# Run-time skipping of the expert tiles beyond the real count on the tensor engine, with a flag row added to the tile table

A Trainium2 kernel in raw Bass, reviewed for correctness before it was run.

## The reference

~~~python
import numpy as np
import jax
import jax.numpy as jnp
def _softmax(x, axis=-1):
    return jax.nn.softmax(x, axis=axis)
def _gelu(x):
    return jax.nn.gelu(x, approximate=True)
def _silu(x):
    return jax.nn.silu(x)
def _sigmoid(x):
    return jax.nn.sigmoid(x)
def _layernorm(x, axis=-1, eps=1e-05):
    m = jnp.mean(x, axis=axis, keepdims=True)
    v = jnp.var(x, axis=axis, keepdims=True)
    return (x - m) / jnp.sqrt(v + eps)
def _scatter_add(tgt, idx, src, axis=0):
    return tgt.at[idx].add(src)
def _segment_sum(src, seg, n):
    return jax.ops.segment_sum(src, seg, n)
kernel_name = 'mk_pixart_resid_d1_seqx_r4_b0005e'
def setup_inputs(seed: int=0):
    np.random.seed(seed)
    _w = jnp.asarray
    def _rec_inputs():
        import jax
        import jax.numpy as jnp
        _rk = jax.random.key(seed)
        x = -0.0002928 + 1 * jax.random.normal(jax.random.fold_in(_rk, 1), (16, 128, 512), jnp.float32)
        _lenS = 128 - jax.random.randint(jax.random.fold_in(_rk, 7), (16,), 0, max(1, 128 // 4) + 1, jnp.int32)
        _lenS2 = 128 - jax.random.randint(jax.random.fold_in(_rk, 8), (16,), 0, max(1, 128 // 4) + 1, jnp.int32)
        _ctx_2048P = jax.random.normal(jax.random.fold_in(_rk, 11), (16, 16, 512), jnp.float32)
        _ctx_2048c = jax.random.dirichlet(jax.random.fold_in(_rk, 511), 0.3 * jnp.ones((16,), jnp.float32), (16, 128))
        _ctx_2048t = jnp.einsum('bsk,bkd->bsd', _ctx_2048c, _ctx_2048P)
        _ctx_2048t = _ctx_2048t * jax.lax.rsqrt(jnp.mean(jnp.square(_ctx_2048t)) + 1e-12) * 0.953939
        ctx_2048 = -1.39393e-06 + 0.999914 * (_ctx_2048t + 0.3 * jax.random.normal(jax.random.fold_in(_rk, 611), (16, 128, 512), jnp.float32))
        itok_B_779_1933 = jax.random.randint(jax.random.fold_in(_rk, 12), (16,), 779, 1934, jnp.int32)
        return (x, ctx_2048, itok_B_779_1933)
    x, ctx_2048, itok_B_779_1933 = _rec_inputs()
    def _L0_xcond_setup():
        import jax, jax.numpy as jnp
        import numpy as np
        NUM_HEADS = 8
        HEAD_DIM = 64
        AVG_K_LENGTH = 20
        SCALE = 1.0 / (HEAD_DIM ** 0.5 * float(np.log(AVG_K_LENGTH)))
        key = jax.random.key(seed)
        k1, k2, k3, k4 = jax.random.split(key, 4)
        B, HD, LQ, LK = (4, NUM_HEADS * HEAD_DIM, 512, 512)
        q = jax.random.normal(k1, (B, HD, LQ), dtype=jnp.float32)
        k = jax.random.normal(k2, (B, HD, LK), dtype=jnp.float32)
        v = jax.random.normal(k3, (B, HD, LK), dtype=jnp.float32)
        k_length = jax.random.randint(k4, (B,), 128, LK + 1, dtype=jnp.int32)
        return {'q': q, 'k': k, 'v': v, 'k_length': k_length}
    _L0_xcond_all = _L0_xcond_setup()
    _L0_xcond_in = {k: v for k, v in _L0_xcond_all.items() if k in ()}
    del _L0_xcond_all
    def _L0_ffn_setup():
        import jax, jax.numpy as jnp
        import numpy as np
        NUM_ACT = 2
        key = jax.random.key(seed)
        k1, k2, k3, k4, k5 = jax.random.split(key, 5)
        B, S, D, I, E = (4, 128, 512, 1024, 8)
        x = jax.random.normal(k1, (B, S, D), dtype=jnp.float32)
        gate_w = jax.random.normal(k2, (E, D), dtype=jnp.float32) * 0.02
        w1 = jax.random.normal(k3, (E, I, D), dtype=jnp.float32) * 0.02
        w2 = jax.random.normal(k4, (E, D, I), dtype=jnp.float32) * 0.02
        w3 = jax.random.normal(k5, (E, I, D), dtype=jnp.float32) * 0.02
        return {'x': x, 'gate_w': gate_w, 'w1': w1, 'w2': w2, 'w3': w3}
    _L0_ffn_all = _L0_ffn_setup()
    _L0_ffn_in = {k: v for k, v in _L0_ffn_all.items() if k in ('gate_w', 'w1', 'w2', 'w3')}
    del _L0_ffn_all
    return {'x': x, 'ctx_2048': ctx_2048, 'itok_B_779_1933': itok_B_779_1933, 'L0_ffn_gate_w': _L0_ffn_in['gate_w'], 'L0_ffn_w1': _L0_ffn_in['w1'], 'L0_ffn_w2': _L0_ffn_in['w2'], 'L0_ffn_w3': _L0_ffn_in['w3']}
def reference(x, ctx_2048, itok_B_779_1933, L0_ffn_gate_w, L0_ffn_w1, L0_ffn_w2, L0_ffn_w3):
    import jax
    import jax.numpy as jnp
    def _L0_xcond_ref(q, k, v, k_length):
        import jax, jax.numpy as jnp
        import numpy as np
        NUM_HEADS = 8
        HEAD_DIM = 64
        AVG_K_LENGTH = 20
        SCALE = 1.0 / (HEAD_DIM ** 0.5 * float(np.log(AVG_K_LENGTH)))
        b, hd, lq = q.shape
        lk = k.shape[-1]
        d = hd // NUM_HEADS
        qh = q.reshape(b, NUM_HEADS, d, lq)
        kh = k.reshape(b, NUM_HEADS, d, lk)
        vh = v.reshape(b, NUM_HEADS, d, lk)
        s = SCALE * jnp.log(k_length.astype(jnp.float32))[:, None, None, None]
        attn = jnp.einsum('bhdq,bhdk->bhqk', qh, kh)
        attn = jax.nn.softmax(s * attn, axis=-1)
        out = jnp.einsum('bhqk,bhdk->bhdq', attn, vh)
        return out.reshape(b, hd, lq)
    def _L0_ffn_ref(x, gate_w, w1, w2, w3):
        import jax, jax.numpy as jnp
        import numpy as np
        NUM_ACT = 2
        B, S, D = x.shape
        xt = x.reshape(-1, D)
        scores = jnp.einsum('ti,ei->te', xt, gate_w)
        probs = jax.nn.softmax(scores, axis=-1)
        expert_weights, expert_indices = jax.lax.top_k(probs, NUM_ACT)
        expert_weights = expert_weights / expert_weights.sum(axis=-1, keepdims=True)
        x1 = jax.nn.silu(jnp.einsum('ti,eoi->teo', xt, w1))
        x3 = jnp.einsum('ti,eoi->teo', xt, w3)
        expert_outs_all = jnp.einsum('teo,eio->tei', x1 * x3, w2)
        sel = jnp.take_along_axis(expert_outs_all, expert_indices[:, :, None], axis=1)
        out = jnp.einsum('tai,ta->ti', sel, expert_weights)
        return out.reshape(B, S, D)
    x = x + _L0_xcond_ref(_layernorm(x, axis=-1), ctx_2048, ctx_2048, itok_B_779_1933)
    x = x + _L0_ffn_ref(_layernorm(x, axis=-1), L0_ffn_gate_w, L0_ffn_w1, L0_ffn_w2, L0_ffn_w3)
    return x
_drawn_inputs = setup_inputs
def setup_inputs(seed=0):
    import zlib
    import numpy as np
    out = dict(_drawn_inputs(seed))
    spreads = {}
    factors = {}
    for name, (base, spread) in spreads.items():
        noise = np.random.default_rng([zlib.crc32(name.encode()), seed]).standard_normal(out[name].shape)
        drawn = base * np.exp(spread * noise) if base else spread * noise
        out[name] = jnp.asarray(drawn.astype(out[name].dtype))
    for name, factor in factors.items():
        out[name] = (out[name] * factor).astype(out[name].dtype)
    return out
~~~

## The kernel before

This version passed the check below.

Parts that the change does not touch are left out, as marked.

~~~python
from contextlib import ExitStack
import numpy as np
import concourse.bass as bass
from concourse import mybir
ALU = mybir.AluOpType
ACT = mybir.ActivationFunctionType
F32 = mybir.dt.float32
BF16 = mybir.dt.bfloat16
I32 = mybir.dt.int32
U32 = mybir.dt.uint32
AX_X = mybir.AxisListType.X
P = 128
LOOP_FIRST, LOOP_LAST = 2, 6
LEAD = 4
ENGINE_STEPS = {"prep": 14, "z": 4, "route_a": 6, "route_b": 5}
class Batch:
    def __init__(self, pair, parity, low, high):
        self.pair, self.parity = pair, parity
        self.low, self.high = low, high
    @property
    def n(self):
        return self.pair * 2 + self.parity
    def plus(self, k):
        p = self.parity + k
        return Batch(self.pair + p // 2, p % 2, self.low + k, self.high + k)
    def within(self, first, last):
        inside = first <= self.low and self.high <= last
        assert inside or self.high < first or self.low > last
        return inside
class Steps:
    def __init__(self, wait, sem, index, each):
        self.wait, self.sem, self.index, self.each, self.done = wait, sem, index, each, 0
    def step(self, instruction):
        self.done += 1
        instruction.then_inc(self.sem, 1)
        self.wait(self.sem, self.index * self.each + self.done)
    def end(self):
        assert self.done == self.each, (self.done, self.each)
def build(nc, x, ctx_kv, lengths, wpack, gate_t, out):
    B, HD, L = x.shape
    LK = ctx_kv.shape[2]
    H = 8
    DH = HD // H
    E, _, WLEN = wpack.shape
    D = L
    I = WLEN // (3 * D // P)
    KD, KI = D // P, I // P
    assert WLEN == KD * I * 2 + KI * D and HD == P and L == LK == 512
    SCALE = 1.0 / (64 ** 0.5 * float(np.log(20)))
    EPS = 1e-5
    TOK = B * P
    REG = TOK + P
    T = (2 * TOK + E * (P - 1)) // P
    CH = 1024
    NCH = WLEN // CH
    KROWS, MROW = 6 * DH, 6 * DH
    pd = nc.dram_tensor("parts_dram", [B, 2, P, 6, L], BF16, kind="Internal").ap()
    zs = nc.dram_tensor("slots_dram", [E * REG, D], F32, kind="Internal").ap()
    ys = nc.dram_tensor("expert_out_dram", [T * P, D], F32, kind="Internal").ap()
    sums_dram = nc.dram_tensor("sums_dram", [B, H, L], F32, kind="Internal").ap()
    recips_dram = nc.dram_tensor("recips_dram", [B, H, L], F32, kind="Internal").ap()
    maxima_dram = nc.dram_tensor("maxima_dram", [B, 2, H * L], BF16, kind="Internal").ap()
    with ExitStack() as cx:
        def sb(name, shape, dt):
            return cx.enter_context(nc.sbuf_tensor(name, shape, dt))
        def pb(name, shape, dt=F32):
            return cx.enter_context(nc.psum_tensor(name, shape, dt))
        def sem(name):
            return cx.enter_context(nc.semaphore(name))
        xres = sb("xres", [P, B, L], F32)
        W = sb("W", [P, 2 * 2 * WLEN], BF16)
        stage = sb("stage", [P, 2, CH], F32)
        ident = sb("ident", [P, P], F32)
        numbers = sb("numbers", [P, E], F32)
        first_rows = sb("first_rows", [P, E], F32)
        scores2 = sb("scores2", [P, B, 2], F32)
        experts2 = sb("experts2", [P, B, 2], F32)
        rows = sb("rows", [P, B, 2], F32)
        half = 2 * WLEN
        probs = W[:, half:half + 16384].bitcast(F32).rearrange("p (b j k q) -> p b j k q", b=2, j=4, k=2)
        ks = W[:, half + 16384:half + 24576].rearrange("p (b h k) -> p b h k", b=2, h=H)
        U = sb("U", [P, 11264], F32)
# ... lines 83 to 96 left out
        selb = sb("selb", [8, P], F32)
        r8 = sb("r8", [8, L], F32)
        den = sb("den", [P, 32], F32)
        rden = sb("rden", [P, 32], F32)
        nm = sb("nm", [P, 2, P], F32)
        mrow = sb("mrow", [32, 2, P], BF16)
        len_i = sb("len_i", [P, B], I32)
        len_f = sb("len_f", [P, B], F32)
        sb_col = sb("sb_col", [P, B], F32)
        st1 = sb("st1", [P, 6], F32)
        mv1 = sb("mv1", [P, 2, 2], F32)
        st2 = sb("st2", [P, 6], F32)
        mv2 = sb("mv2", [P, 2], F32)
        mhalf = sb("mhalf", [P, 1], F32)
        zero = sb("zero", [P, 1], F32)
        psc = sb("psc", [P, 4], F32)
        zsc = sb("zsc", [P, 4], F32)
        gw = sb("gw", [P, KD, E], F32)
        sorted8 = sb("sorted8", [P, E], F32)
        order8 = sb("order8", [P, E], U32)
        masks = sb("masks", [P, 2, E], F32)
        place = sb("place", [P, 3, E], F32)
        maskb = sb("maskb", [P, E], BF16)
        mask_sum = sb("mask_sum", [P, E], BF16)
        ltri = sb("ltri", [P, P], BF16)
        onesb = sb("onesb", [P, P], BF16)
        idx = sb("idx", [P, 2, 2], I32)
        tio_i = sb("tio_i", [P, T], I32)
        tio = sb("tio", [P, 2, T], F32)
        upto = sb("upto", [P, E, E], F32)
        tab = sb("tab", [P, 3, T], I32)
        etab = sb("etab", [P, 2, E], I32)
        fidx = sb("fidx", [P, B, 2], I32)
        gexp = sb("gexp", [P, B], F32)
        gate = sb("gate", [P, 2, B], F32)
        small = U[:, 8192:9216]
        t3 = U[:, 7168:7168 + T * (E - 1)].rearrange("p (t e) -> p t e", e=E - 1)
        c3 = U[:, 7680:7680 + 2 * B * E].rearrange("p (n e) -> p n e", e=E)
        k3 = U[:, 7936:7936 + E * B].rearrange("p (e k) -> p e k", k=B)
        tiles, cum, tbase, base, delta, zero_rows, total = (small[:, n * E:(n + 1) * E] for n in range(7))
        expt, row_t = small[:, 128:128 + T], small[:, 192:192 + T]
        at_base = small[:, 256:256 + 2 * B]
        xrow = U[:, 0:1024].rearrange("p (b d) -> p b d", b=2)
        xT = U[:, 1024:2048].bitcast(BF16).rearrange("p (b s k t) -> p b s k t", b=2, s=2, k=KD)
        act_g = U[:, 2048:3072]
        hbuf = U[:, 3072:4096]
        hT = U[:, 4096:6144].bitcast(BF16).rearrange("p (b s k t) -> p b s k t", b=2, s=2, k=KI)
        yb = U[:, 6144:7168].rearrange("p (b d) -> p b d", b=2)
        gb = U[:, 7168:11264].rearrange("p (b a d) -> p b a d", b=4, a=2)
        sc = [pb(f"scores{i}", [P, 512]) for i in range(2)]
        p1 = [pb(f"rows{i}", [P, 1024]) for i in range(2)]
        ob = pb("heads_out", [P, 512])
        misc = pb("misc", [P, 512])
        up = [[p1[0][:, 0:512], p1[1][:, 0:512]], [p1[0][:, 512:1024], p1[1][:, 512:1024]]]
        hTp = [sc[0], sc[1]]
        names = """setup numbered consts rows_set gate_in len_in ln_ready sb_ready chain table_chain prep_steps z_steps
            route_a_steps route_b_steps pd_out sums_out rec_out m_out den_in rec_in m_in cv_in p1_ready p1_used scores_ready
            exp_done pv_done og_ready vt_ps vt_ready u_ready us_ready r_ready t_ready x1_ready x1_kept zt_ps zt_ready
            gate_ready gate_used mask_ready rank_ready rank_used idx_ready rec_ready st1_steps
            st2_steps st1_ready st2_ready prep_done z_ready mt_ready m_steps m_ready chunk_steps w_ready
            tab_ready zero_out tiles_done xt_ps xt_hi xt_lo up_ready silu_done h_ready ht_ps ht_hi ht_lo
            yb_ready pool_held dve_held sp_held gexp_ready gate_w_ready comb_steps comb_done out_done attn_done routed cnt_ready zero_ready""".split()
        S = {n: sem(n) for n in names}
# ... lines 160 to 162 left out
        w_in = [sem(f"w_in{i}") for i in range(2)]
        xrow_in = [sem(f"xrow_in{i}") for i in range(2)]
        y_out = [sem(f"y_out{i}") for i in range(2)]
        g_in = [sem(f"g_in{i}") for i in range(4)]
        def slots(engine, body):
            for b in range(-3, 2 * LOOP_FIRST):
                body(Batch(b // 2, b % 2, b, b))
            with engine.Fori(LOOP_FIRST, LOOP_LAST) as i:
                for par in range(2):
                    body(Batch(i, par, 2 * LOOP_FIRST + par, 2 * LOOP_LAST - 2 + par))
            for b in range(2 * LOOP_LAST, B + 2):
                body(Batch(b // 2, b % 2, b, b))
        N_CONST = 10
        block = cx.enter_context(nc.Block())
        @block.sync
        def _(sp):
# ... lines 179 to 193 left out
            def slot(b):
# ... lines 195 to 227 left out
                if ahead2:
                    sp.wait_ge(S["pd_out"], b.n * 96 + 288)
                    sp.nop().then_inc(S["sp_held"], 1)
                    if b.within(0, B - 1):
                        sp.wait_ge(S["scores_ready"], b.n * 32 + 16)
                    reload(pbt, 0)
                if behind:
                    sp.wait_ge(S["rec_out"], b.n * 16)
                    sp.nop().then_inc(S["sp_held"], 1)
                    if b.within(2, B):
                        sp.wait_ge(S["r_ready"], b.n - 1)
# ... lines 239 to 255 left out
            for e in range(E):
                r = sp.value_load(etab[0:1, 0, e:e + 1], min_val=0, max_val=E * REG - P)
                sp.dma_start(zs[bass.ds(r, P), :], cv[:, :]).then_inc(S["zero_out"], 16)
            sp.wait_ge(S["zero_out"], 16 * E)
# ... lines 260 to 262 left out
            def load_tile(t, par):
                r = sp.value_load(tab[0:1, 0, bass.ds(t, 1)], min_val=0, max_val=E * REG - P)
                sp.dma_start(xrow[:, par, :], zs[bass.ds(r, P), :]).then_inc(xrow_in[par], 16)
            def store_tile(t, par):
                sp.wait_ge(S["yb_ready"], t + 1)
                sp.dma_start(ys[bass.ds(t * P, P), :], yb[:, par, :]).then_inc(y_out[par], 16)
            load_tile(0, 0)
            load_tile(1, 1)
            with sp.Fori(0, (T - 3) // 2) as i:
                for par in range(2):
                    sp.wait_ge(S["xt_ps"], i * 2 + par + 1)
                    load_tile(i * 2 + par + 2, par)
                    store_tile(i * 2 + par, par)
            sp.wait_ge(S["xt_ps"], T - 2)
            load_tile(T - 1, 0)
            store_tile(T - 3, 0)
            store_tile(T - 2, 1)
            store_tile(T - 1, 0)
            with sp.Fori(0, B) as b:
                sp.wait_ge(S["comb_done"], b + 1)
                sp.dma_start(out[bass.ds(b, 1)].rearrange("o p d -> p o d"), xres[:, bass.ds(b, 1), :]) \
# ... lines 284 to 286 left out
        def _(pool):
            g = nc.gpsimd
            def hold(semaphore, value):
                pool.wait_ge(semaphore, value)
                g.nop().then_inc(S["pool_held"], 1)
            k = S["setup"]
            g.memset(ident[:, :], 0.0).then_inc(k, 1)
            g.memset(selu[:, :, :], 0.0).then_inc(k, 1)
            g.memset(selb[:, :], 0.0).then_inc(k, 1)
            g.memset(ltri[:, :], 1.0).then_inc(k, 1)
            g.memset(vt, 0.0).then_inc(k, 1)
            hold(k, 5)
            c = S["consts"]
            g.affine_select(out=ident[:, :], in_=ident[:, :], compare_op=ALU.not_equal, fill=1.0, base=0,
                            pattern=[[-1, P]], channel_multiplier=1).then_inc(c, 1)
            for gr in range(2):
                v = selu[:, gr, :].rearrange("p (h d) -> p h d", h=H)
                g.affine_select(out=v, in_=v, compare_op=ALU.not_equal, fill=1.0, base=128 * gr,
                                pattern=[[-32, H], [-1, DH]], channel_multiplier=1).then_inc(c, 1)
            v = selb[:, :].rearrange("p (h d) -> p h d", h=H)
            g.affine_select(out=v, in_=v, compare_op=ALU.not_equal, fill=1.0, base=0,
                            pattern=[[-1, H], [0, DH]], channel_multiplier=1).then_inc(c, 1)
            g.affine_select(out=ltri[:, :], in_=ltri[:, :], compare_op=ALU.is_gt, fill=0.0, base=0,
                            pattern=[[1, P]], channel_multiplier=-1).then_inc(c, 1)
            g.memset(onesb[:, :], 1.0).then_inc(c, 1)
            g.memset(vt[:, :, :, :, DH:DH + 1], 1.0).then_inc(c, 1)
            g.memset(nm[:, :, :], 0.0).then_inc(c, 1)
            g.memset(mhalf[:, :], -0.5).then_inc(c, 1)
            g.memset(zero[:, :], 0.0).then_inc(c, 1)
            g.iota(tio_i[:, :], pattern=[[1, T]], base=0, channel_multiplier=0).then_inc(S["numbered"], 1)
            hold(c, N_CONST)
            def high_low(steps, dst_hi, dst_lo, src, tmp=None, moving=False):
                if moving:
                    steps.step(g.tensor_tensor(dst_hi, src, zero[:, :].to_broadcast(src.shape), ALU.add))
                else:
                    steps.step(g.tensor_scalar(dst_hi, src, 1.0, 0.0, ALU.mult, ALU.add))
                steps.step(g.tensor_tensor(tmp if tmp is not None else dst_lo, src, dst_hi, ALU.subtract))
            def split_chunk(dst_half, col, n, n_pair, par, moving=False):
                steps = Steps(hold, S["chunk_steps"], n, 2)
                hold(w_in[par], n_pair * 16 + 16)
                base = dst_half * half
                high_low(steps, W[:, bass.ds(col + base, CH)], W[:, bass.ds(col + (base + WLEN), CH)],
                         stage[:, par, :], moving=moving)
                steps.end()
            def slot(b):
                pbt = b.plus(2)
                if pbt.within(0, B - 1):
                    st = Steps(hold, S["prep_steps"], pbt.n, ENGINE_STEPS["prep"])
                    hold(S["st1_ready"], b.n + 3)
                    if pbt.within(0, 0):
                        hold(S["sb_ready"], 1)
                    if pbt.within(2, B - 1):
                        hold(S["pd_out"], b.n * 96 + 96)
                    mean, var = mv1[:, pbt.parity, 0:1], mv1[:, pbt.parity, 1:2]
                    st.step(g.tensor_scalar(psc[:, 0:1], var, EPS, 1.0, ALU.add, ALU.mult))
                    st.step(g.tensor_tensor(psc[:, 1:2], psc[:, 0:1], mhalf[:, :], ALU.pow))
                    st.step(g.tensor_tensor(psc[:, 2:3], psc[:, 1:2], sb_col[:, bass.ds(pbt.n, 1)], ALU.mult))
                    st.step(g.tensor_scalar(psc[:, 3:4], mean, -1.0, 0.0, ALU.mult, ALU.add))
                    st.step(g.tensor_tensor(norm[:, :], xres[:, bass.ds(pbt.n, 1), :].rearrange("p o q -> p (o q)"),
                                            psc[:, 3:4].to_broadcast([P, L]), ALU.add))
                    st.step(g.tensor_scalar(norm[:, :], norm[:, :], psc[:, 2:3], 0.0, ALU.mult, ALU.add))
                    pt = parts[:, pbt.parity]
                    for c0, src in ((0, norm[:, :]), (3, cin[:, pbt.parity, :])):
                        high_low(st, pt[:, c0, :], None, src, rest[:, :])
                        high_low(st, pt[:, c0 + 1, :], pt[:, c0 + 2, :], rest[:, :])
                    st.end()
                    g.nop().then_inc(S["prep_done"], 1)
                if b.within(1, 1):
                    for n in range(2):
                        pool.dma_start(stage[:, n, :], wpack[0, :, n * CH:(n + 1) * CH]).then_inc(w_in[n], 16)
                if b.within(2, 1 + NCH):
                    n = b.n - 2
                    split_chunk(0, n * CH, n, b.pair - 1, b.parity, moving=True)
                    if b.within(2, NCH - 1):
                        pool.dma_start(stage[:, b.parity, :], wpack[0, :, bass.ds((n + 2) * CH, CH)]) \
                            .then_inc(w_in[b.parity], 16)
                    if b.within(1 + NCH, 1 + NCH):
                        g.nop().then_inc(S["w_ready"], 1)
                pv2 = b.plus(-2)
                if pv2.within(0, B - 1):
                    hold(S["idx_ready"], b.n - 1)
                    for a in range(2):
                        pool.indirect_dma_start(
                            out=zs[:, :], out_offset=bass.IndirectOffsetOnAxis(ap=idx[:, b.parity, a:a + 1], axis=0),
                            in_=z[:, b.parity, :], in_offset=None).then_inc(slots_out[b.parity], 16)
                pv = b.plus(-1)
                if pv.within(0, B - 1):
# ... lines 374 to 376 left out
                    xr = xres[:, bass.ds(pv.n, 1), :].rearrange("p o q -> p (o q)")
                    g.tensor_tensor(x1[:, :], xr, tb[:, :], ALU.add).then_inc(S["x1_ready"], 1)
                    hold(S["st2_ready"], b.n)
                    st = Steps(hold, S["z_steps"], pv.n, ENGINE_STEPS["z"])
# ... lines 381 to 387 left out
                    st.end()
                    g.nop().then_inc(S["z_ready"], 1)
            slots(pool, slot)
            def expert(e, e_par, n0):
# ... lines 392 to 394 left out
                for ch in range(NCH):
                    split_chunk(e_par, ch * CH, n0 + ch, (n0 + ch - ch % 2) // 2 if isinstance(n0, int)
                                else e * (NCH // 2) + ch // 2, ch % 2)
                    if ch + 2 < NCH:
                        pool.dma_start(stage[:, ch % 2, :], wpack[bass.ds(e, 1), :, (ch + 2) * CH:(ch + 3) * CH]
                                       .rearrange("o p c -> p (o c)")).then_inc(w_in[ch % 2], 16)
                g.nop().then_inc(S["w_ready"], 1)
            hold(S["attn_done"], 1)
            expert(1, 1, NCH)
# ... lines 404 to 423 left out
        def _(act):
# ... lines 425 to 481 left out
            def x_high(t, par):
                act.wait_ge(S["xt_ps"], t + 1)
                s.activation(xT[:, par, 0], misc[:, :].rearrange("p (k t) -> p k t", k=KD), ACT.Copy) \
                    .then_inc(S["xt_hi"], 1)
            def tile(t, par, first=False, last=False):
                if not first:
                    act.wait_ge(S["h_ready"], t * 2)
                for n in range(2):
                    act.wait_ge(S["up_ready"], t * 2 + n + 1)
                    s.activation(act_g[:, n * 512:(n + 1) * 512], up[n][0], ACT.Silu).then_inc(S["silu_done"], 1)
                if not last:
                    x_high(t + 1, 1 - par)
                act.wait_ge(S["ht_ps"], t + 1)
                for n in range(2):
                    s.activation(hT[:, par, 0, 4 * n:4 * n + 4, :], hTp[n][:, :].rearrange("p (k t) -> p k t", k=4),
# ... lines 497 to 505 left out
        def _(dve):
            v = nc.vector
            dve.wait_ge(S["ln_ready"], 2)
            v.tensor_scalar(sb_col[:, :], sb_col[:, :], SCALE, None, ALU.mult).then_inc(S["sb_ready"], 1)
            dve.wait_ge(S["consts"], N_CONST)
            st = Steps(dve.wait_ge, S["table_chain"], 0, 5)
            dve.wait_ge(S["numbered"], 1)
            st.step(v.tensor_copy(tio[:, 0, :], tio_i[:, :]))
            st.step(v.tensor_copy(numbers[:, :], tio_i[:, 0:E]))
# ... lines 515 to 526 left out
            def slot(b):
                nb, pv, pv2, ahead2 = b.plus(1), b.plus(-1), b.plus(-2), b.plus(2)
                def maxima(ks_):
                    for i in ks_:
# ... lines 531 to 537 left out
                        v.tensor_reduce(nm[:, bb.parity, 2 * k:2 * k + 2],
                                        p1[k % 2][:, :].rearrange("p (c k) -> p c k", c=2), AX_X, ALU.max,
                                        negate=True).then_inc(S["p1_used"], 1)
                routes = pv2.within(0, B - 1)
                maxima(range(0, 2))
                if routes:
                    a_steps = Steps(dve.wait_ge, S["route_a_steps"], pv2.n, ENGINE_STEPS["route_a"])
                    dve.wait_ge(S["gate_ready"], b.n - 1)
                    two = experts2[:, bass.ds(pv2.n, 1), :].rearrange("p o a -> p (o a)")
                    v.nop().then_inc(S["dve_held"], 1)
                    a_steps.step(v.max(sorted8[:, :], misc[:, 0:E]))
                    v.nop().then_inc(S["dve_held"], 1)
                    a_steps.step(v.max_index(order8[:, :], sorted8[:, :], misc[:, 0:E]))
                    v.nop().then_inc(S["gate_used"], 1)
                maxima(range(2, 3))
                if routes:
# ... lines 554 to 559 left out
                    a_steps.end()
                    v.nop().then_inc(S["mask_ready"], 1)
                maxima(range(3, 7))
                if pv.within(0, B - 1):
# ... lines 564 to 567 left out
                if routes:
                    b_steps = Steps(dve.wait_ge, S["route_b_steps"], pv2.n, ENGINE_STEPS["route_b"])
                    dve.wait_ge(S["rank_ready"], b.n - 1)
                    b_steps.step(v.tensor_tensor(place[:, 2, :], misc[:, 0:E], first_rows[:, :], ALU.add))
                    v.nop().then_inc(S["rank_used"], 1)
                    b_steps.step(v.tensor_tensor(mask_sum[:, :], mask_sum[:, :], maskb[:, :], ALU.add))
                    b_steps.step(v.tensor_tensor(place[:, 0:2, :], masks[:, :, :],
                                                 place[:, 2, :].unsqueeze(1).to_broadcast([P, 2, E]), ALU.mult))
                if routes:
                    row = rows[:, bass.ds(pv2.n, 1), :].rearrange("p o a -> p (o a)")
                    b_steps.step(v.tensor_reduce(row, place[:, 0:2, :], AX_X, ALU.add))
                    if b.within(4, B + 1):
                        dve.wait_ge(slots_out[pv2.parity], pv2.pair * 32)
                    v.nop().then_inc(S["dve_held"], 1)
                    b_steps.step(v.tensor_copy(idx[:, b.parity, :], row))
                    b_steps.end()
                    v.nop().then_inc(S["idx_ready"], 1)
                maxima(range(7, 10))
                lb = b.plus(3)
                if lb.within(0, B - 1):
# ... lines 588 to 594 left out
                    dve.wait_ge(S["st1_steps"], b.n + 4)
                    v.nop().then_inc(S["dve_held"], 1)
                    v.bn_aggr(mv1[:, lb.parity, :], st1[:, :]).then_inc(S["st1_ready"], 1)
                if b.within(-2, -2):
# ... lines 599 to 615 left out
                if pv.within(0, B - 1):
# ... lines 617 to 620 left out
                        .then_inc(S["st2_steps"], 1)
                    dve.wait_ge(S["st2_steps"], b.n)
                    if pv.within(1, B - 1):
                        dve.wait_ge(S["z_ready"], b.n - 1)
                    v.nop().then_inc(S["dve_held"], 1)
                    v.bn_aggr(mv2[:, :], st2[:, :]).then_inc(S["st2_ready"], 1)
                maxima(range(14, 16))
            slots(dve, slot)
            st = Steps(dve.wait_ge, S["table_chain"], 1, 5)
            link = st.step
            dve.wait_ge(S["pv_done"], 4 * B)
            link(v.tensor_tensor(gexp[:, :].unsqueeze(2), scores2[:, :, 1:2], scores2[:, :, 0:1], ALU.subtract))
            v.nop().then_inc(S["routed"], 1)
            link(v.memset(cv[:, :], 0.0))
            link(v.tensor_tensor(c3, numbers[:, :].unsqueeze(1).to_broadcast([P, 2 * B, E]),
                                 experts2[:, :, :].rearrange("p b a -> p (b a)").unsqueeze(2).to_broadcast([P, 2 * B, E]), ALU.is_equal))
            dve.wait_ge(S["cnt_ready"], 1)
            cnt = misc[:, 0:E]
            link(v.tensor_tensor(zero_rows, cnt, first_rows[:, :], ALU.add))
            link(v.tensor_copy(etab[:, 0, :], zero_rows))
            v.nop().then_inc(S["zero_ready"], 1)
            link(v.tensor_tensor(k3, cnt.unsqueeze(2).to_broadcast([P, E, B]),
                                 tio[:, 1, 0:B].unsqueeze(1).to_broadcast([P, E, B]), ALU.is_gt))
            link(v.tensor_reduce(tiles, k3, AX_X, ALU.add))
            link(v.tensor_tensor(upto[:, :, :], upto[:, :, :], tiles.unsqueeze(1).to_broadcast([P, E, E]), ALU.mult))
            link(v.tensor_reduce(cum, upto[:, :, :], AX_X, ALU.add))
            link(v.tensor_scalar(etab[:, 1, :], cum, 1.0, None, ALU.add))
            link(v.tensor_tensor(t3, tio[:, 0, :].unsqueeze(2).to_broadcast([P, T, E - 1]),
                                 cum[:, 0:E - 1].unsqueeze(1).to_broadcast([P, T, E - 1]), ALU.is_ge))
            link(v.tensor_reduce(expt, t3, AX_X, ALU.add))
            link(v.tensor_scalar(tab[:, 2, :], expt, 1.0, None, ALU.add))
            link(v.tensor_copy(tab[:, 1, :], expt))
            link(v.tensor_scalar(tab[:, 1, :], tab[:, 1, :], 1, None, ALU.bitwise_and))
            link(v.tensor_scalar(delta, tiles, -float(P), float(REG), ALU.mult, ALU.add))
            link(v.tensor_tensor(t3, t3, delta[:, 0:E - 1].unsqueeze(1).to_broadcast([P, T, E - 1]), ALU.mult))
            link(v.tensor_reduce(row_t, t3, AX_X, ALU.add))
            link(v.tensor_tensor(row_t, row_t, tio[:, 1, :], ALU.add))
            link(v.tensor_scalar(tab[:, 0, :], row_t, zero_rows[:, E - 1:E], None, ALU.min))
            v.nop().then_inc(S["tab_ready"], 1)
            link(v.tensor_tensor(tbase, cum, tiles, ALU.subtract))
            link(v.scalar_tensor_tensor(base, tbase, -float(P), first_rows[:, :], ALU.mult, ALU.add))
            link(v.tensor_tensor(c3, c3, base.unsqueeze(1).to_broadcast([P, 2 * B, E]), ALU.mult))
            link(v.tensor_reduce(at_base, c3, AX_X, ALU.add))
            link(v.tensor_tensor(fidx[:, :, :], rows[:, :, :], at_base.rearrange("p (b a) -> p b a", a=2), ALU.subtract))
            dve.wait_ge(S["gexp_ready"], 1)
            link(v.tensor_scalar(gate[:, 1, :], gexp[:, :], 1.0, None, ALU.add))
            link(v.reciprocal(gate[:, 0, :], gate[:, 1, :]))
            link(v.tensor_tensor(gate[:, 1, :], gexp[:, :], gate[:, 0, :], ALU.mult))
            def x_low(t, par):
                dve.wait_ge(S["xt_hi"], t + 1)
                v.tensor_tensor(xT[:, par, 1], misc[:, :].rearrange("p (k t) -> p k t", k=KD), xT[:, par, 0],
                                ALU.subtract).then_inc(S["xt_lo"], 1)
            def take_y(t, par, early=False):
                dve.wait_ge(S["tiles_done"], t + 2)
                if not early:
                    dve.wait_ge(y_out[par], (t - par) * 8)
                v.tensor_copy(yb[:, par, :], ob[:, :]).then_inc(S["yb_ready"], 1)
            def tile(t, par, first=False, last=False, early=False):
                if not first:
                    dve.wait_ge(S["ht_ps"], t)
                for n in range(2):
                    dve.wait_ge(S["silu_done"], t * 2 + n + 1)
                    v.tensor_tensor(hbuf[:, n * 512:(n + 1) * 512], up[n][1], act_g[:, n * 512:(n + 1) * 512],
                                    ALU.mult).then_inc(S["h_ready"], 1)
                if not last:
                    x_low(t + 1, 1 - par)
                if not first:
                    take_y(t - 1, 1 - par, early)
                for n in range(2):
# ... lines 690 to 692 left out
            x_low(0, 0)
            tile(0, 0, first=True)
            tile(1, 1, early=True)
            tile(2, 0, early=True)
            with dve.Fori(1, (T - 3) // 2) as i:
                tile(i * 2 + 1, 1)
                tile(i * 2 + 2, 0)
            tile(T - 2, 1)
            tile(T - 1, 0, last=True)
            take_y(T - 1, 0)
            v.nop().then_inc(S["comb_steps"], 1)
            with dve.Fori(0, B // 4) as i:
                for r in range(4):
                    b = i * 4 + r
                    dve.wait_ge(g_in[r], i * 32 + 32)
                    xr = xres[:, bass.ds(b, 1), :].rearrange("p o q -> p (o q)")
                    v.scalar_tensor_tensor(xr, gb[:, r, 0, :], gate[:, 0, bass.ds(b, 1)], xr, ALU.mult, ALU.add) \
                        .then_inc(S["comb_steps"], 1)
                    dve.wait_ge(S["comb_steps"], b + 2)
                    v.scalar_tensor_tensor(xr, gb[:, r, 1, :], gate[:, 1, bass.ds(b, 1)], xr, ALU.mult, ALU.add) \
                        .then_inc(S["comb_done"], 1)
        @block.tensor
        def _(pe):
# ... lines 716 to 719 left out
            def slot(b):
# ... lines 721 to 738 left out
                def score(w, u):
# ... lines 740 to 745 left out
                    m.matmul(sc[u % 2][:, :], ks[:, b.parity, h, kc * P:(kc + 1) * P], qs[:, b.parity, h, :],
                             start=True, stop=True).then_inc(S["scores_ready"], 1)
                def values(bb, w, kk):
                    if kk == 0:
# ... lines 750 to 762 left out
                for w in range(4):
                    for u in range(8):
# ... lines 765 to 804 left out
                        if (w, u) == (2, 7) and behind:
                            pe.wait_ge(S["rec_in"], b.n * 16)
                            if reader:
                                pe.wait_ge(*reader)
                            m.matmul(misc[:, :], selb[:, :], r8[:, :], start=True, stop=True).then_inc(S["r_ready"], 1)
                            reader = (S["t_ready"], b.n)
                        if (w, u) == (3, 0) and ahead:
# ... lines 812 to 824 left out
            pe.wait_ge(S["og_ready"], 2 * B)
            m.nop().then_inc(S["attn_done"], 1)
            pe.wait_ge(S["rank_used"], B)
            pe.wait_ge(S["route_b_steps"], ENGINE_STEPS["route_b"] * B)
            m.matmul(misc[:, 0:E], onesb[:, :], mask_sum[:, :], start=True, stop=True).then_inc(S["cnt_ready"], 1)
            pe.wait_ge(S["tab_ready"], 1)
            m.nop().then_inc(S["tiles_done"], 1)
            def x_tile(t, par, first=False):
                pe.wait_ge(xrow_in[par], (t - par) * 8 + 16)
                if not first:
                    pe.wait_ge(S["xt_lo"], t)
                for k in range(KD):
                    ins = m.transpose(misc[:, k * P:(k + 1) * P], xrow[:, par, k * P:(k + 1) * P], ident[:, :])
                ins.then_inc(S["xt_ps"], 1)
            def split_products(bank, stat, w_off, n_chunks, stride, col):
                for k in range(n_chunks):
# ... lines 841 to 845 left out
            def half_of(t):
                e = pe.value_load(tab[0:1, 1, bass.ds(t, 1)], min_val=0, max_val=1)
                return e * half
            def up_tile(t, par, first=False):
                ready = pe.value_load(tab[0:1, 2, bass.ds(t, 1)], min_val=1, max_val=E)
                off = half_of(t)
                pe.wait_ge(S["w_ready"], ready)
                pe.wait_ge(S["xt_lo"], t + 1)
                for n in range(2):
                    if not first:
                        pe.wait_ge(S["h_ready"], t * 2 - 1 + n)
                    for wn in range(2):
                        ins = split_products(up[n][wn], xT[:, par], off, KD, I, wn * KD * I + n * 512)
                    ins.then_inc(S["up_ready"], 1)
            def down_tile(t, par, first=False):
                off = half_of(t)
                pe.wait_ge(S["ht_lo"], t * 2 + 2)
                if not first:
                    pe.wait_ge(S["yb_ready"], t)
                ins = split_products(ob[:, :], hT[:, par], off, KI, D, 2 * KD * I)
                ins.then_inc(S["tiles_done"], 1)
            def h_tile(t, par, first=False):
                pe.wait_ge(S["h_ready"], t * 2 + 2)
                if not first:
                    pe.wait_ge(S["ht_lo"], t * 2)
                for k in range(KI):
                    ins = m.transpose(hTp[k // 4][:, (k % 4) * P:(k % 4 + 1) * P], hbuf[:, k * P:(k + 1) * P], ident[:, :])
                ins.then_inc(S["ht_ps"], 1)
            def tile(t, par, last=False, second=False):
                up_tile(t, par)
                if not last:
                    x_tile(t + 1, 1 - par)
                down_tile(t - 1, 1 - par, first=second)
                h_tile(t, par)
            x_tile(0, 0, first=True)
            up_tile(0, 0, first=True)
            x_tile(1, 1)
            h_tile(0, 0, first=True)
            tile(1, 1, second=True)
            tile(2, 0)
            with pe.Fori(1, (T - 3) // 2) as i:
                tile(i * 2 + 1, 1)
                tile(i * 2 + 2, 0)
            tile(T - 2, 1)
            tile(T - 1, 0, last=True)
            down_tile(T - 1, 0)
def kernel(x, ctx_2048, itok_B_779_1933, L0_ffn_gate_w, L0_ffn_w1, L0_ffn_w2, L0_ffn_w3):
    import concourse.bacc as _bacc
    from concourse.bass_utils import run_bass_kernel_spmd as _run
    def chunked(w):
        w = np.asarray(w)
        e, o, i = w.shape
        return w.transpose(0, 2, 1).reshape(e, i // P, P, o).transpose(0, 2, 1, 3).reshape(e, P, i // P * o)
    arrays = {
        "x_dram": np.ascontiguousarray(x),
        "ctx_dram": np.ascontiguousarray(ctx_2048),
        "lengths_dram": np.ascontiguousarray(itok_B_779_1933),
        "wpack_dram": np.ascontiguousarray(np.concatenate(
            [chunked(L0_ffn_w1), chunked(L0_ffn_w3), chunked(L0_ffn_w2)], axis=2)),
        "gate_dram": np.ascontiguousarray(np.asarray(L0_ffn_gate_w).T),
    }
    nc = _bacc.Bacc("TRN2", target_bir_lowering=False, num_devices=1)
    args = [nc.dram_tensor(n, a.shape, mybir.dt.from_np(a.dtype), kind="ExternalInput").ap() for n, a in arrays.items()]
    out = nc.dram_tensor("out_dram", arrays["x_dram"].shape, F32, kind="ExternalOutput").ap()
    build(nc, *args, out)
    r = _run(nc, [arrays], core_ids=[0])
    return r.results[0]["out_dram"]
~~~

## The change

The expert phase is unrolled for the worst case of T = 39 row tiles, but the routing fills only between 32 and 39 of them. The change adds a fourth row to `tab` that says for each step whether the tensor engine still has work. From step 33 on, the tensor engine branches on that flag. A skipped step does no matmuls and only raises the semaphores that the other engines count, so their loops keep their fixed trip counts.

~~~diff
--- before.py
+++ after.py
@@ -50,8 +50,9 @@
     EPS = 1e-5
     TOK = B * P
     REG = TOK + P
     T = (2 * TOK + E * (P - 1)) // P
+    SURE = 2 * TOK // P
     CH = 1024
     NCH = WLEN // CH
     KROWS, MROW = 6 * DH, 6 * DH
     pd = nc.dram_tensor("parts_dram", [B, 2, P, 6, L], BF16, kind="Internal").ap()
@@ -120,12 +121,12 @@
         mask_sum = sb("mask_sum", [P, E], BF16)
         ltri = sb("ltri", [P, P], BF16)
         onesb = sb("onesb", [P, P], BF16)
         idx = sb("idx", [P, 2, 2], I32)
-        tio_i = sb("tio_i", [P, T], I32)
-        tio = sb("tio", [P, 2, T], F32)
+        tio_i = sb("tio_i", [P, T + 1], I32)
+        tio = sb("tio", [P, 2, T + 1], F32)
         upto = sb("upto", [P, E, E], F32)
-        tab = sb("tab", [P, 3, T], I32)
+        tab = sb("tab", [P, 4, T + 1], I32)
         etab = sb("etab", [P, 2, E], I32)
         fidx = sb("fidx", [P, B, 2], I32)
         gexp = sb("gexp", [P, B], F32)
         gate = sb("gate", [P, 2, B], F32)
@@ -312,9 +313,9 @@
             g.memset(vt[:, :, :, :, DH:DH + 1], 1.0).then_inc(c, 1)
             g.memset(nm[:, :, :], 0.0).then_inc(c, 1)
             g.memset(mhalf[:, :], -0.5).then_inc(c, 1)
             g.memset(zero[:, :], 0.0).then_inc(c, 1)
-            g.iota(tio_i[:, :], pattern=[[1, T]], base=0, channel_multiplier=0).then_inc(S["numbered"], 1)
+            g.iota(tio_i[:, :], pattern=[[1, T + 1]], base=0, channel_multiplier=0).then_inc(S["numbered"], 1)
             hold(c, N_CONST)
             def high_low(steps, dst_hi, dst_lo, src, tmp=None, moving=False):
                 if moving:
                     steps.step(g.tensor_tensor(dst_hi, src, zero[:, :].to_broadcast(src.shape), ALU.add))
@@ -644,19 +645,20 @@
             link(v.tensor_reduce(tiles, k3, AX_X, ALU.add))
             link(v.tensor_tensor(upto[:, :, :], upto[:, :, :], tiles.unsqueeze(1).to_broadcast([P, E, E]), ALU.mult))
             link(v.tensor_reduce(cum, upto[:, :, :], AX_X, ALU.add))
             link(v.tensor_scalar(etab[:, 1, :], cum, 1.0, None, ALU.add))
-            link(v.tensor_tensor(t3, tio[:, 0, :].unsqueeze(2).to_broadcast([P, T, E - 1]),
+            link(v.tensor_tensor(t3, tio[:, 0, 0:T].unsqueeze(2).to_broadcast([P, T, E - 1]),
                                  cum[:, 0:E - 1].unsqueeze(1).to_broadcast([P, T, E - 1]), ALU.is_ge))
             link(v.tensor_reduce(expt, t3, AX_X, ALU.add))
-            link(v.tensor_scalar(tab[:, 2, :], expt, 1.0, None, ALU.add))
-            link(v.tensor_copy(tab[:, 1, :], expt))
-            link(v.tensor_scalar(tab[:, 1, :], tab[:, 1, :], 1, None, ALU.bitwise_and))
+            link(v.tensor_scalar(tab[:, 2, 0:T], expt, 1.0, None, ALU.add))
+            link(v.tensor_copy(tab[:, 1, 0:T], expt))
+            link(v.tensor_scalar(tab[:, 1, 0:T], tab[:, 1, 0:T], 1, None, ALU.bitwise_and))
             link(v.tensor_scalar(delta, tiles, -float(P), float(REG), ALU.mult, ALU.add))
             link(v.tensor_tensor(t3, t3, delta[:, 0:E - 1].unsqueeze(1).to_broadcast([P, T, E - 1]), ALU.mult))
             link(v.tensor_reduce(row_t, t3, AX_X, ALU.add))
-            link(v.tensor_tensor(row_t, row_t, tio[:, 1, :], ALU.add))
-            link(v.tensor_scalar(tab[:, 0, :], row_t, zero_rows[:, E - 1:E], None, ALU.min))
+            link(v.tensor_tensor(row_t, row_t, tio[:, 1, 0:T], ALU.add))
+            link(v.tensor_scalar(tab[:, 0, 0:T], row_t, zero_rows[:, E - 1:E], None, ALU.min))
+            link(v.tensor_scalar(tab[:, 3, :], tio[:, 0, :], cum[:, E - 1:E], None, ALU.is_le))
             v.nop().then_inc(S["tab_ready"], 1)
             link(v.tensor_tensor(tbase, cum, tiles, ALU.subtract))
             link(v.scalar_tensor_tensor(base, tbase, -float(P), first_rows[:, :], ALU.mult, ALU.add))
             link(v.tensor_tensor(c3, c3, base.unsqueeze(1).to_broadcast([P, 2 * B, E]), ALU.mult))
@@ -876,20 +878,42 @@
                 if not last:
                     x_tile(t + 1, 1 - par)
                 down_tile(t - 1, 1 - par, first=second)
                 h_tile(t, par)
+            def maybe_tile(t, par, last=False):
+                needed = pe.value_load(tab[0:1, 3, bass.ds(t, 1)], min_val=0, max_val=1)
+                with pe.If(needed > 0):
+                    tile(t, par, last)
+                with pe.Else():
+                    pe.wait_ge(S["ht_ps"], t)
+                    pe.wait_ge(S["tiles_done"], t)
+                    for n in range(2):
+                        m.nop().then_inc(S["up_ready"], 1)
+                    if not last:
+                        pe.wait_ge(xrow_in[1 - par], (t + 1 - (1 - par)) * 8 + 16)
+                        m.nop().then_inc(S["xt_ps"], 1)
+                    m.nop().then_inc(S["tiles_done"], 1)
+                    m.nop().then_inc(S["ht_ps"], 1)
             x_tile(0, 0, first=True)
             up_tile(0, 0, first=True)
             x_tile(1, 1)
             h_tile(0, 0, first=True)
             tile(1, 1, second=True)
             tile(2, 0)
-            with pe.Fori(1, (T - 3) // 2) as i:
+            with pe.Fori(1, SURE // 2) as i:
                 tile(i * 2 + 1, 1)
                 tile(i * 2 + 2, 0)
-            tile(T - 2, 1)
-            tile(T - 1, 0, last=True)
-            down_tile(T - 1, 0)
+            with pe.Fori(SURE // 2, (T - 3) // 2) as i:
+                maybe_tile(i * 2 + 1, 1)
+                maybe_tile(i * 2 + 2, 0)
+            maybe_tile(T - 2, 1)
+            maybe_tile(T - 1, 0, last=True)
+            needed = pe.value_load(tab[0:1, 3, T:T + 1], min_val=0, max_val=1)
+            with pe.If(needed > 0):
+                down_tile(T - 1, 0)
+            with pe.Else():
+                pe.wait_ge(S["tiles_done"], T)
+                m.nop().then_inc(S["tiles_done"], 1)
 def kernel(x, ctx_2048, itok_B_779_1933, L0_ffn_gate_w, L0_ffn_w1, L0_ffn_w2, L0_ffn_w3):
     import concourse.bacc as _bacc
     from concourse.bass_utils import run_bass_kernel_spmd as _run
     def chunked(w):
~~~

## The check

The check is the build for the chip, then a run in the instruction-level simulator with its race detector on. The run must end, and the outputs must be finite and agree with the reference within bounds. The ways it can end:

A. it passes
B. a data race: two accesses to the same memory (SBUF, PSUM or DRAM) that nothing orders, a PSUM bank conflict among them
C. a semaphore race: a wait that different increments can meet, or an increment or clear that is not ordered with a wait and can change what the wait sees
D. deadlock or hang: instructions wait on each other for ever, whether the build finds the cycle, the simulator stops, or the run times out
E. NaN or inf turns up in an output or on the way
F. wrong values: finite, but they differ from the reference by more than the check allows
G. a read of memory that was never written or still holds another tile's data, or an access out of bounds
H. the build refuses the kernel: no space, an operand or instruction that the hardware rules do not allow, or a check of the builder such as low-precision accumulation
I. the chip stops the program with an error

## The review, before the run

**Flags and trip counts.** TOK is 2048, so T = 5112 // 128 = 39 and SURE = 32. `tile(t)` contains `down_tile(t - 1)`, so step t is needed exactly when t <= total, and `ALU.is_le` against `cum[:, E - 1:E]` says that. Since total >= 32, the unconditional steps up to 32 are right. `Fori(1, 16)` covers 3..32, `Fori(16, 18)` covers 33..36, then come 37, 38 and the flag at T for `down_tile(38)`. The flags are monotone, so no matmul follows the first skip.

**Table.** `tio_i`, `tio` and `tab` grow to T + 1. The visible old uses are cut to `0:T`, and row 3 is fully written before the `tab_ready` nop. Column T of rows 0..2 is never read. The growth is under 200 bytes per partition. The added `link` step only moves a counter that the visible code uses on VectorE alone.

**Counts in a skipped step.** A real step adds up_ready 2, xt_ps 1 (except the last), tiles_done 1 and ht_ps 1. The Else adds the same. With the initial nop, tiles_done is t before step t, so `wait_ge(S["tiles_done"], t)` can be met. The final Else waits for 39 and makes 40, which `take_y(38)` needs.

**Nop increments.** A nop can fire ahead of PE work in flight. `wait_ge(S["ht_ps"], t)` first drains everything through `h_tile(t - 1)`, because PE completes in order. That also protects `xT`, `hbuf` and `hT` from being overwritten under a matmul.

**xrow.** The Else waits for load t+1 before raising xt_ps, so SP's load t+3 into the same half follows it. The stores and `y_out` are untouched.

**misc.** The Else drops the `xt_lo` wait, so `x_high(t+1)` might meet `x_low(t)`. SP issues load t+1 only after `store_tile(t-2)` has waited for yb_ready >= t-1. `take_y(t-2)` follows `x_low(t)` on VectorE. The `xrow_in` wait therefore orders the two.

**act_g, xT, hT between ScalarE and VectorE.** ScalarE's h_ready >= 2t covers the reads of `act_g` for t-1. By VectorE order it also covers `x_low(t-1)` and the low split of t-2. No read/write pair is left open.

**hTp, the least trusted place.** A real `h_tile(t)` waits for ht_lo >= 2t; the Else does not. ScalarE's high copy of step t and VectorE's subtract of step t-1 then read the same bank with no semaphore between them. With `x_high` and its DMA wait in between, they stay apart in time.

Step 38 has no `x_high`. If 37 and 38 are the only skips, estimates of 0.57 µs per ScalarE operation and 0.66 µs per VectorE operation put the two reads within about 0.1 µs of overlap. The Trainium skill's PSUM page counts read against read from two engines as a collision on the chip. Both accesses are reads of settled data, so a detector that needs a write will not object; one that counts bank reads will.

**Deadlock.** Load t+1 needs xt_ps >= t and `take_y(t-2)`. Both depend only on step t-1 or earlier. The up_ready nops come before the `xrow_in` wait. Pool's reuse of W is still fed by tiles_done.

**Values.** Skipped steps push stale but finite PSUM contents into rows of `ys` that no `fidx` names. Every bank they read was written earlier. The real tiles compute as before.

**Build.** `pe.If` and `pe.Else` are not used elsewhere in the shown code. `value_load` on this engine already is.

A 60%, B 24%, C 4%, D 3%, E 1%, F 2%, G 1%, H 4%, I 1%

Forecast: A

## The result

The version failed with a data race.

~~~text
PsumBankConflict: PSUM bank conflict (core 0): DVE READ(scores0) and the earlier Activation READ(scores0) both use PSUM bank 0, partitions 0-31, and nothing orders them: the earlier instruction is Activation instruction #805 and engine DVE is only synchronized with Activation instructions through #801. Two engines may not access one 2048-byte PSUM bank within the same 32-partition quadrant at the same time, reads included and whether or not their bytes overlap (here partitions 0-127 on Activation and 0-127 on DVE): the bank is one single-ported RAM per partition and the hardware does not arbitrate. On trn2 the NEFF runs to completion and NRT reports TRAINIUM_NC_ERROR_TYPE_PSUM_COLLISION (NRT_EXEC_COMPLETED_WITH_ERR, code 1004), a colliding read can return corrupted data and a colliding Activation or DVE write is mostly dropped; measured for every pairing of a PE write, an Activation read or write and a DVE read or write in one block, clean across quadrants and across banks. Order the two with a semaphore wait, or put them on different banks. (neuron-cc's scheduler fences such pairs, in a pass concourse does not run; Tile serializes the accesses to each PSUM bank.)
Prior Instruction I-3903 : ACT Activation wait:S[ht_ps]>=39 out=[dt.bfloat16@U_set+8192:[[22528, 128], [1, 512]]] in=[dt.float32@scores0_set:[[512, 128], [1, 512]], 0, 1, 0] func=ActivationFunctionType.Copy  update:S[ht_hi]++1
Current Instruction I-5208 : DVE TensorTensor wait:S[ht_hi]>=75 out=[dt.bfloat16@U_set+11264:[[22528, 128], [1, 512]]] in=[dt.float32@scores0_set:[[512, 128], [1, 512]], dt.bfloat16@U_set+10240:[[22528, 128], [1, 512]]] op=AluOpType.subtract  update:S[ht_lo]++1
~~~

## The repair

A later version passed the same check. Against the failing version:

~~~diff
--- before.py
+++ after.py
@@ -878,26 +878,29 @@
                 if not last:
                     x_tile(t + 1, 1 - par)
                 down_tile(t - 1, 1 - par, first=second)
                 h_tile(t, par)
             def maybe_tile(t, par, last=False):
                 needed = pe.value_load(tab[0:1, 3, bass.ds(t, 1)], min_val=0, max_val=1)
                 with pe.If(needed > 0):
                     tile(t, par, last)
                 with pe.Else():
-                    pe.wait_ge(S["ht_ps"], t)
-                    pe.wait_ge(S["tiles_done"], t)
+                    pe.wait_ge(S["xt_lo"], t + 1)
+                    pe.wait_ge(S["h_ready"], t * 2)
                     for n in range(2):
                         m.nop().then_inc(S["up_ready"], 1)
                     if not last:
                         pe.wait_ge(xrow_in[1 - par], (t + 1 - (1 - par)) * 8 + 16)
                         m.nop().then_inc(S["xt_ps"], 1)
+                    pe.wait_ge(S["ht_lo"], t * 2)
+                    pe.wait_ge(S["yb_ready"], t - 1)
                     m.nop().then_inc(S["tiles_done"], 1)
+                    pe.wait_ge(S["h_ready"], t * 2 + 2)
                     m.nop().then_inc(S["ht_ps"], 1)
             x_tile(0, 0, first=True)
             up_tile(0, 0, first=True)
             x_tile(1, 1)
             h_tile(0, 0, first=True)
             tile(1, 1, second=True)
             tile(2, 0)
             with pe.Fori(1, SURE // 2) as i:
                 tile(i * 2 + 1, 1)
@@ -905,19 +908,20 @@
             with pe.Fori(SURE // 2, (T - 3) // 2) as i:
                 maybe_tile(i * 2 + 1, 1)
                 maybe_tile(i * 2 + 2, 0)
             maybe_tile(T - 2, 1)
             maybe_tile(T - 1, 0, last=True)
             needed = pe.value_load(tab[0:1, 3, T:T + 1], min_val=0, max_val=1)
             with pe.If(needed > 0):
                 down_tile(T - 1, 0)
             with pe.Else():
-                pe.wait_ge(S["tiles_done"], T)
+                pe.wait_ge(S["ht_lo"], 2 * T)
+                pe.wait_ge(S["yb_ready"], T - 1)
                 m.nop().then_inc(S["tiles_done"], 1)
 def kernel(x, ctx_2048, itok_B_779_1933, L0_ffn_gate_w, L0_ffn_w1, L0_ffn_w2, L0_ffn_w3):
     import concourse.bacc as _bacc
     from concourse.bass_utils import run_bass_kernel_spmd as _run
     def chunked(w):
         w = np.asarray(w)
         e, o, i = w.shape
         return w.transpose(0, 2, 1).reshape(e, i // P, P, o).transpose(0, 2, 1, 3).reshape(e, P, i // P * o)
     arrays = {
~~~

## Which parts matter

Each of these was run through the same check:

- only the part of the repair at lines 894 to 895 (from `m.nop().then_inc(S["tiles_done"], 1)`) of the failing version: passed the check
- only the part of the repair at lines 914 to 914 (from `pe.wait_ge(S["tiles_done"], T)`) of the failing version: failed with a data race, as before

## Why

The fault is in the `pe.Else()` branch of `maybe_tile`. A skipped step raises `ht_ps` with `m.nop().then_inc(S["ht_ps"], 1)` after waiting only for `ht_ps` and `tiles_done`, both of which PE raises, and, except in the last step, for `xrow_in`. The real path raises `ht_ps` in `h_tile`. There PE first waits for `pe.wait_ge(S["h_ready"], t * 2 + 2)` and `pe.wait_ge(S["ht_lo"], t * 2)`. Those waits kept PE from reading `hbuf` before it was written and from rewriting `hTp` too early. They also kept ScalarE's next high copy behind VectorE's previous low split, and the skipped path lost that second effect.

The counts identify the pair.
- **ScalarE:** the instruction waits for `ht_ps`>=39. With `act.wait_ge(S["ht_ps"], t + 1)` this is t = 38. Its output offset 8192 is `hT` with par 0, high part.
- **VectorE:** the instruction waits for `ht_hi`>=75. With two high copies per step, 75 is the first copy of step 37. Its output offset 11264 is 8192 + 2048 + 1024, which is par 1, low part.

Both instructions read `scores0`, which is `hTp[0]`, in bank 0.

Step 38 must have been skipped. A real `h_tile(38)` needs `ht_lo`>=76, so `ht_ps` could not reach 39 before the low split of step 37.

In VectorE's code, step 37 runs the two multiplies, then `x_low(38)`, then `take_y(36)`, then the low split. ScalarE's step 38 waits for `h_ready`>=76, and the multiplies of step 37 already meet that. `up_ready` and `ht_ps` come from nops that follow nothing VectorE does after those multiplies. ScalarE's copy of step 38 is therefore free to run before VectorE's split of step 37, and in this run it came first.

From VectorE's side, the last ScalarE work it has waited for is the first high copy of step 37. Counting ScalarE's shown order (high, high, Silu, Silu, high) places the copy of step 38 four instructions later. That agrees with #801 and #805.

The repair at lines 894 to 895 removes the fault, and its run alone passed. It adds three waits.
- `pe.wait_ge(S["ht_lo"], t * 2)`: at t = 38 it requires 76, which is both low splits of step 37. It orders the reported pair directly, so this is a cure and not a silencing.
- `pe.wait_ge(S["h_ready"], t * 2 + 2)`: it requires the multiplies of step 38, which follow those splits in VectorE's code. By the code it would also order the pair.
- `pe.wait_ge(S["yb_ready"], t - 1)`: it requires `take_y(36)`, which comes before the low split. It does not order this pair.

Whether either of the first two suffices alone is not run.

The change at line 914 alone failed as before. It acts only after `ht_ps` has been raised. The new waits at lines 887 to 888 (`xt_lo`, `h_ready`) were not needed to pass.

The skip of step 38 shows that the real tile count is from 32 to 37. By the code, each skipped step lacks the same order. Why this pair was the one reported is not shown, and neither is whether the two reads overlapped in time. Other routings are not run.

## On a chip

It can do harm if the two reads overlap in time: the Trainium skill's "PSUM — Partial Sum Buffer" measured ScalarE read against VectorE read on one bank and quadrant as a collision, with status 1004 and mostly wrong data. By the code, the values read for steps 37 and 38 feed only skipped down products here, so the expected damage is the error status rather than wrong outputs. Whether the reads would overlap on a chip is not shown.

## The review in hindsight

The review found the cause and then chose another letter. It wrote that a real `h_tile(t)` waits for `ht_lo` while the Else does not. It concluded that ScalarE's copy of step t and VectorE's subtract of step t-1 read one bank "with no semaphore between them". It also singled out step 38. That is the reported pair.

The step that went wrong was "Both accesses are reads of settled data, so a detector that needs a write will not object". The review added "one that counts bank reads will", but its forecast sided with the first clause, which nothing supported and which came directly after a citation of the page that counts such reads as a collision. A bank conflict was moreover a named form of case B.

The other weak step was "they stay apart in time". There the length of a DMA wait, and at step 38 latency estimates "within about 0.1 µs of overlap", stood in for an order. The durations rest on no line of code, and the report objects that "nothing orders them".

Arithmetic on the shown lines closes the question. At t = 38, `act.wait_ge(S["h_ready"], t * 2)` needs 76, which the multiplies of step 37 reach. `take_y` and the low split, the last loop there with its body left out, come later in VectorE's `tile`. No other wait in the skipped path depends on that split.

The condition that 37 and 38 both be skipped was not needed, since a skip of step 38 alone leaves the pair unordered.

## What to carry to other kernels

When a branch replaces real work with bare semaphore increments, list every wait the real path made before each increment and ask which other engines relied on it. A wait that seems to guard only the skipped write may also be what keeps two readers of one PSUM bank apart. Treat two engines' reads of one bank and quadrant as a conflict unless a semaphore orders them. A timing estimate does not close such a case.
